# A change to a kernel

A Trainium2 kernel in raw Bass. Each change is traced through the code before it is run; then its result is given, and at the end why.

## The inputs

The reference program's inputs, by name, type and shape:

~~~text
x: float32 [100000, 64]
src: int32 [25000]
dst: int32 [25000]
edge_attr_16: float32 [25000, 16]
edge_attr_32: float32 [25000, 32]
edge_attr_4: float32 [25000, 4]
L0_gnn_W1: float32 [64, 80]
L0_gnn_W2: float32 [64, 64]
L0_gnn_attn: float32 [128]
L0_gnn_bias: float32 [64]
L1_gnn_w_l: float32 [3, 64, 64]
L1_gnn_b_l: float32 [3, 64]
L1_gnn_w_r: float32 [3, 64, 64]
L1_gnn_gamma: float32 [3, 64]
L1_gnn_beta: float32 [3, 64]
L1_gnn_w_res: float32 [64, 64]
L1_gnn_b_res: float32 [64]
L1_gnn_w_fc: float32 [64, 64]
L1_gnn_b_fc: float32 [64]
L2_gnn_W_msg: float32 [2, 132, 64]
L2_gnn_b_msg: float32 [2, 64]
L2_gnn_W_ih: float32 [2, 64, 192]
L2_gnn_W_hh: float32 [2, 64, 192]
L2_gnn_b_ih: float32 [2, 192]
L2_gnn_b_hh: float32 [2, 192]
L3_gnn_W1: float32 [160, 128]
L3_gnn_b1: float32 [128]
L3_gnn_W2: float32 [128, 64]
L3_gnn_b2: float32 [64]
L3_gnn_Wn: float32 [64, 64]
L3_gnn_bn: float32 [64]
~~~

## The kernel

This version passes the check below. Parts that the changes do not touch are left out, as marked.

~~~python
from contextlib import ExitStack
import concourse.bass as bass
from concourse import mybir
F32 = mybir.dt.float32
I32 = mybir.dt.int32
ALU = mybir.AluOpType
ACT = mybir.ActivationFunctionType
P = 128
D = 64
H = 2
COLS = 512
TILE = H * COLS
Q = COLS // P
B = 4
EPS = 1e-5
BIG = 1e30
OUTSIDE = 1 << 20
def build(nc, a, out):
    N = a["x"].shape[0]
    E = a["src"].shape[0]
    TM = -(-N // TILE)
    TE = -(-E // TILE)
    SLOTS = TE * TILE
    LAST_E = E - (TE - 1) * TILE
    LAST_P = LAST_E // Q
    assert LAST_E % Q == 0 and LAST_E <= COLS and N < OUTSIDE and N % 8 == 0
    norm = lambda l: [f"{s}{l}" for s in ("centred", "squared", "variance", "logvar", "rstd", "normed")]
    sage = lambda i: norm(1 + i) + [f"relu{i}", f"added{i}"] + (["residual_mm"] if i == 0 else [])
    gru = lambda r: [f"{s}{r}" for s in ("gate_r", "gate_z", "gate_n", "sig_r", "sig_z", "reset", "tanh",
                                         "diff", "scaled", "hidden")]
    save = lambda l: [f"turned_out{l}", f"rows_out{l}"]
    chain = (["turned_in", "x_in"] + norm(0) + sage(0) + sage(1) + sage(2) + norm(4) + gru(0) + gru(1)
             + ["summed"] + norm(5))
    saves = sum((save(l) for l in range(1, 7)), [])
    gather2 = ["turned_in", "turned_dst", "src_in", "x_in", "turned_edge", "edge_in"]
    PHASES = [
        ("main", TM, chain + norm(6) + save(7)),
        ("src", TE, chain + saves),
        ("d0", TE, gather2 + ["same", "hidden_mm", "small_slope", "leaky", "penalty", "logits", "max_before",
                              "new_weight", "max_step", "max_shift", "inv_degree", "decay_exp", "weight_exp",
                              "weighted", "inv_den", "mixed"] + norm(0) + save(1)),
        ("d1", TE, ["turned_in", "mean"] + sage(0) + save(2)),
        ("d2", TE, ["turned_in", "mean"] + sage(1) + save(3)),
        ("d3", TE, ["turned_in", "mean"] + sage(2) + norm(4) + save(4)),
        ("d4", TE, ["turned_in", "turned_edge", "times_degree", "message", "message_in", "reset_sum"] + gru(0)
         + save(5)),
        ("d5", TE, ["turned_in", "turned_edge", "times_degree", "message", "message_in", "reset_sum"] + gru(1)
         + ["summed"] + norm(5) + save(6)),
        ("d6", TE, gather2 + ["hidden_mm", "hidden_relu0", "hidden_relu1", "message", "mean"] + norm(6) + save(7)),
    ]
    tiles_of = {ph: tiles for ph, tiles, _ in PHASES}
    kind = lambda stage: stage.rstrip("0123456789")
    turn, turns, base, count = {}, {}, {}, {}
    for ph, tiles, stages in PHASES:
# ... lines 55 to 60 left out
    SCANS = [("d0", 4)] + [(f"d{k}", 1) for k in (1, 2, 3)] + [("d4", 2), ("d5", 2), ("d6", 1)]
    scan_base, n = {}, 0
    for ph, k in SCANS:
        scan_base[ph] = (n, k)
        n += 2 * k * TE
    def slot_uses(ph, b):
        return -(-(tiles_of[ph] - b) // B)
    LOADS = {"main": 1, "d0": 4, "d1": 3, "d2": 3, "d3": 4, "d4": 5, "d5": 6, "d6": 5}
    GATHERS = {"src": 8, "d0": 16, "d1": 8, "d2": 8, "d3": 8, "d4": 8, "d5": 8, "d6": 16}
    STORES = {"main": 1, "src": 6, "d0": 2, "d1": 2, "d2": 2, "d3": 2, "d4": 2, "d5": 2}
    KEEPS = {"d0": 4, "d1": 1, "d2": 1, "d3": 1, "d4": 1, "d5": 1}
    SCATTERS = {"d6": 8}
    def before(table, ph, b):
        v = 0
        for name, _, _ in PHASES:
            if name == ph:
                return v
            v += 16 * table.get(name, 0) * slot_uses(name, b)
        return v
    with ExitStack() as ctx:
        def sb(name, shape, dt=F32):
            return ctx.enter_context(nc.sbuf_tensor(name, shape, dt))
        def dram(name, shape, dt=F32):
            return nc.dram_tensor(name, shape, dt, kind="Internal").ap()
        def sem(name):
            return ctx.enter_context(nc.semaphore(name))
        S = {k: sem(k) for k in count}
# ... lines 88 to 90 left out
        kept = [sem(f"kept{b}") for b in range(B)]
        scattered = [sem(f"scattered{b}") for b in range(B)]
        carried, scanned = sem("carried"), sem("scanned")
# ... lines 94 to 110 left out
        def ring(name, cols=COLS, dt=F32):
            return [sb(f"{name}{b}", [P, cols], dt) for b in range(B)]
        rows, rows2, edges, rows_o = ring("rows"), ring("rows2"), ring("edges"), ring("rows_o")
        X, Y, Z, R, W = ring("X"), ring("Y"), ring("Z"), ring("R"), ring("W")
        XS, EF, AG, DN, DC, MSG = ring("XS"), ring("EF"), ring("AG"), ring("DN"), ring("DC"), ring("MSG")
        SAME, DEG = ring("SAME"), ring("DEG")
        MX = ring("MX", COLS + 1)
        IDS = ring("IDS", COLS + 1, I32)
        carry = sb("carry", [P, 1])
        PA = [ctx.enter_context(nc.psum_tensor(f"PA{b}", [P, COLS], F32)) for b in range(B)]
        PB = [ctx.enter_context(nc.psum_tensor(f"PB{b}", [P, COLS], F32)) for b in range(B)]
        NT = 10
# ... lines 123 to 139 left out
        bias = sb("bias", [P, 32])
        bcol = {n: bias[:, i:i + 1] for i, n in enumerate(cols)}
        NC = 8
# ... lines 143 to 156 left out
        def load_block(name, src, row=0, k=D):
            for h in range(H):
                weight_loads.append((wraw[h * D + row:h * D + row + k, names.index(name), h * D:h * D + src.shape[-1]],
                                     src))
# ... lines 161 to 199 left out
        def each_batch(eng, ph, body, peel=False):
            full = tiles_of[ph] // B * B
            if peel:
                body(0, B)
            with eng.Fori(B if peel else 0, full - B + 1, B) as t:
                body(t, B)
            if tiles_of[ph] > full:
                body(full, tiles_of[ph] - full)
        def halves(nb):
            cut = (nb + 1) // 2
            return [range(0, cut), range(cut, nb)][:min(nb, 2)]
        def batch_size(ph, t):
            return min(B, tiles_of[ph] - t) if isinstance(t, int) else B
        def wait(eng, ph, stage, t, b):
            k = kind(stage)
            eng.wait_ge(S[k], t * turns[ph, k] + (base[ph, k] + turn[ph, stage] * batch_size(ph, t) + b + 1))
        def wait_before(eng, ph, stage, t, b):
            k = kind(stage)
            v = base[ph, k] + turn[ph, stage] * B + b + 1 - turns[ph, k] * B
            assert v >= 0
            eng.wait_ge(S[k], t * turns[ph, k] + v)
        def wait_phase(eng, ph, stage):
            k = kind(stage)
            eng.wait_ge(S[k], base[ph, k] + turns[ph, k] * tiles_of[ph])
        def settle(eng):
            eng.sem_inc(passed, 1)
        def wait_loaded(eng, ph, t, b, k=None):
            k = LOADS[ph] if k is None else k
            eng.wait_ge(loaded[b], t * (4 * LOADS[ph]) + (before(LOADS, ph, b) + 16 * k))
        def wait_gathered(eng, ph, t, b):
            eng.wait_ge(gathered[b], t * (4 * GATHERS[ph]) + (before(GATHERS, ph, b) + 16 * GATHERS[ph]))
        def wait_stored(eng, ph, t, b, k):
            v = before(STORES, ph, b) + 16 * k
            if not isinstance(t, int) or t * 4 * STORES.get(ph, 0) + v > 0:
                eng.wait_ge(stored[b], t * (4 * STORES.get(ph, 0)) + v)
        def scan_place(ph, t, b, k):
            first, per = scan_base[ph]
            if ph == "d0":
                return first + 4 * (k // 2) * batch_size(ph, t) + 4 * b + 2 * (k % 2)
            return first + 2 * (per * b + k)
        def wait_scans(eng, ph, t, b, k):
            eng.wait_ge(scanned, t * (2 * scan_base[ph][1]) + (scan_place(ph, t, b, k - 1) + 2))
        n_id_loads = 3 * H + 1
        @block.tensor
        def _(pe):
# ... lines 245 to 255 left out
            mm(PB[2][:, 0:P], wat["w2"], centre[:, :], start=True, stop=True)
            mm(PB[2][:, P:P + NC], centre[:, :], bias[:, 0:NC], start=True, stop=True).then_inc(prep_pe, 1)
            pe.wait_ge(prep_dve, 2)
            def turn_in(ph, t, b, src, bank, order, stage):
                for q in range(Q):
                    o = bank[b][:, q * P:(q + 1) * P] if order == "any" else bank[b][:, q::Q]
                    last = nc.tensor.transpose(o, src[b][:, q * P:(q + 1) * P], ident[:, :])
                last.then_inc(S[kind(stage)], 1)
            def turn_out(ph, t, bs, st, order, level, after):
                for b in bs:
                    wait(pe, ph, after, t, b)
                    for q in range(Q):
                        i = st[b][:, q * P:(q + 1) * P] if order == "any" else st[b][:, q::Q]
                        last = nc.tensor.transpose(PB[b][:, q * P:(q + 1) * P], i, ident[:, :])
                    last.then_inc(S["turned_out"], 1)
            def variance(ph, t, bs, l):
                for b in bs:
                    wait(pe, ph, f"squared{l}", t, b)
                    mm(PB[b][:, :], mean_block[:, :], R[b][:, :], start=True, stop=True)\
                        .then_inc(S["variance"], 1)
            def product(ph, t, bs, bank, pairs, stage, waits):
                for b in bs:
                    for w in waits:
                        wait(pe, ph, w, t, b)
                    for k, (w, st) in enumerate(pairs):
                        last = mm(bank[b][:, :], w, st[b][:, :], start=(k == 0), stop=(k == len(pairs) - 1))
                    last.then_inc(S[kind(stage)], 1)
            def norm_of(ph, t, bs, l, pairs, waits):
                product(ph, t, bs, PA, pairs, f"centred{l}", waits)
                variance(ph, t, bs, l)
            def sage_layer(ph, t, bs, i, waits, mean):
                st = X if i == 0 else Y
                pairs = [(wc[f"wr{i}"], st)] + ([(wc[f"wl{i}"], AG)] if mean else [])
                norm_of(ph, t, bs, 1 + i, pairs, waits + (["mean"] if mean else []))
            def residual(ph, t, bs):
                product(ph, t, bs, PB, [(wat["wres"], X)], "residual_mm", ["logvar1"])
            def gates(ph, t, bs, r, st, waits, msg):
                m = lambda g: [(wat[f"ih_{g}{r}"], MSG)] if msg else []
                more = ["message_in"] if msg else []
                product(ph, t, bs, PA, [(wat[f"hh_r{r}"], st)] + m("r"), f"gate_r{r}", waits + more)
                product(ph, t, bs, PB, [(wat[f"hh_z{r}"], st)] + m("z"), f"gate_z{r}", [])
            def gates_n(ph, t, bs, r, st, msg):
                for b in bs:
                    wait(pe, ph, f"sig_r{r}", t, b)
                    last = mm(PA[b][:, :], wat[f"hh_n{r}"], st[b][:, :], start=True, stop=True)
                    if msg:
                        wait(pe, ph, f"sig_z{r}", t, b)
                        last = mm(PB[b][:, :], wat[f"ih_n{r}"], MSG[b][:, :], start=True, stop=True)
                    last.then_inc(S["gate_n"], 1)
            def chain_pe(ph, order, saving):
                def body(t, nb):
                    def out_of(level, bs, st, after):
                        if saving:
                            turn_out(ph, t, bs, st, order, level, after)
# ... lines 310 to 325 left out
                        sage_layer(ph, t, bs, 1, ["added0"], False)
                    for bs in halves(nb):
                        out_of(3, bs, Y, "added1")
                        sage_layer(ph, t, bs, 2, ["added1"], False)
                    for bs in halves(nb):
                        norm_of(ph, t, bs, 4, [(wc["wfc"], Y), (centre[:, :], X)], ["added2"])
                    for bs in halves(nb):
                        out_of(4, bs, X, "normed4")
                        gates(ph, t, bs, 0, X, ["normed4"] + ["rows_out4"] * saving, False)
                    for bs in halves(nb):
                        gates_n(ph, t, bs, 0, X, False)
                    for bs in halves(nb):
                        out_of(5, bs, Y, "hidden0")
                        gates(ph, t, bs, 1, Y, ["hidden0"] + ["rows_out5"] * saving, False)
                    for bs in halves(nb):
                        gates_n(ph, t, bs, 1, Y, False)
                    for bs in halves(nb):
                        norm_of(ph, t, bs, 5, [(centre[:, :], Y)], ["summed"])
                    if ph == "main":
                        for bs in halves(nb):
                            norm_of(ph, t, bs, 6, [(wc["wn"], X)], ["normed5"])
                    for bs in halves(nb):
                        out_of(6, bs, X, "normed5")
                        if ph == "main":
# ... lines 350 to 354 left out
            def pb_free(ph, t, b):
                wait_before(pe, ph, f"rows_out{level[ph]}", t, b)
            def phase_over(ph, lev):
                wait_phase(pe, ph, f"rows_out{lev}")
            def turn_edge_inputs(ph, t, nb):
                for b in range(nb):
                    wait_gathered(pe, ph, t, b)
                    pb_free(ph, t, b)
                    turn_in(ph, t, b, rows2, PB, "edge", "turned_dst")
                    turn_in(ph, t, b, rows, PA, "edge", "turned_in")
                for b in range(nb):
                    wait(pe, ph, "src_in", t, b)
                    wait_loaded(pe, ph, t, b)
                    turn_in(ph, t, b, edges, PA, "edge", "turned_edge")
            def d0(t, nb):
                turn_edge_inputs("d0", t, nb)
                for bs in halves(nb):
                    product("d0", t, bs, PA, [(wturned[:, 8, :], XS), (wturned[:, 9, :], EF)], "hidden_mm", ["edge_in"])
                for bs in halves(nb):
                    product("d0", t, bs, PB, [(att_f[:, :], Z), (att_r[:, :], W)], "logits", ["leaky", "x_in"])
                for bs in halves(nb):
                    norm_of("d0", t, bs, 0, [(centre[:, :], X), (wc["w2"], AG)], ["mixed"])
                for bs in halves(nb):
                    turn_out("d0", t, bs, X, "edge", 1, "normed0")
            phase_over("src", 6)
            each_batch(pe, "d0", d0)
            def turn_src(ph, t, bs):
                for b in bs:
                    wait_gathered(pe, ph, t, b)
                    wait_loaded(pe, ph, t, b)
                    turn_in(ph, t, b, rows, PA, "edge", "turned_in")
# ... lines 386 to 405 left out
            def gru_phase(ph, r):
                st = X if r == 0 else Y
                def body(t, nb):
                    for bs in halves(nb):
                        turn_src(ph, t, bs)
                        for b in bs:
                            pb_free(ph, t, b)
                            turn_in(ph, t, b, edges, PB, "edge", "turned_edge")
                    for bs in halves(nb):
                        for b in bs:
                            wait_scans(pe, ph, t, b, 2)
                        product(ph, t, bs, PA, [(wat[f"msg_s{r}"], AG), (wat[f"msg_d{r}"], W),
                                                (wat[f"msg_e{r}"], EF)], "message", ["times_degree"])
                    for bs in halves(nb):
                        gates(ph, t, bs, r, st, [], True)
                    for bs in halves(nb):
                        gates_n(ph, t, bs, r, st, True)
                    if r == 1:
                        for bs in halves(nb):
                            norm_of(ph, t, bs, 5, [(centre[:, :], Y)], ["summed"])
                    for bs in halves(nb):
                        if r == 1:
                            turn_out(ph, t, bs, X, "edge", 6, "normed5")
                        else:
                            turn_out(ph, t, bs, Y, "edge", 5, "hidden0")
                each_batch(pe, ph, body)
# ... lines 432 to 459 left out
        def _(act):
            fn = nc.scalar.activation
            def per_tile(ph, t, bs, stage, waits, op):
                for b in bs:
                    for w in waits:
                        wait(act, ph, w, t, b)
                    op(b).then_inc(S[kind(stage)], 1)
            def norm_of(ph, t, bs, l, bias_id=None):
                c = norm_bias[l if bias_id is None else bias_id]
                per_tile(ph, t, bs, f"squared{l}", [f"centred{l}"],
                         lambda b: fn(R[b][:, :], PA[b][:, :], ACT.Square, bias=bcent[:, c:c + 1]))
                per_tile(ph, t, bs, f"logvar{l}", [f"variance{l}"],
                         lambda b: fn(R[b][:, :], PB[b][:, :], ACT.Ln, bias=eps[:, :]))
                per_tile(ph, t, bs, f"rstd{l}", [f"logvar{l}"],
                         lambda b: fn(R[b][:, :], R[b][:, :], ACT.Exp, scale=-0.5))
            def sage_layer(ph, t, bs, i):
                norm_of(ph, t, bs, 1 + i)
                per_tile(ph, t, bs, f"relu{i}", [f"normed{1 + i}"],
                         lambda b: fn(Z[b][:, :], Z[b][:, :], ACT.Relu, bias=bcol[f"be{i}"], scale=bcol[f"g{i}"]))
            def gates(ph, t, bs, r, msg):
                per_tile(ph, t, bs, f"sig_r{r}", [f"gate_r{r}"],
                         lambda b: fn(R[b][:, :], PA[b][:, :], ACT.Sigmoid, bias=gate_b[:, 2 * r:2 * r + 1]))
                per_tile(ph, t, bs, f"sig_z{r}", [f"gate_z{r}"],
                         lambda b: fn(Z[b][:, :], PB[b][:, :], ACT.Sigmoid, bias=gate_b[:, 2 * r + 1:2 * r + 2]))
            def gates_n(ph, t, bs, r, msg):
                per_tile(ph, t, bs, f"tanh{r}", ["reset_sum" if msg else f"reset{r}"],
                         lambda b: fn(R[b][:, :], R[b][:, :], ACT.Tanh, bias=bcol[f"ih_n{r}"]))
            def rows_out(ph, t, bs, level, k):
                for b in bs:
                    wait(act, ph, f"turned_out{level}", t, b)
                    if ph == "d6":
                        if not (isinstance(t, int) and t == 0):
                            act.wait_ge(scattered[b], t * (4 * 8))
                    wait_stored(act, ph, t, b, k)
                    fn(rows_o[b][:, :], PB[b][:, :], ACT.Copy).then_inc(S["rows_out"], 1)
            act.wait_ge(prep_dve, 3)
            def log_exp_tables():
                nc.scalar.preload_act_table_set("natural_log_exp_and_others")
            def chain_act(ph, saving):
                def body(t, nb):
                    def out_of(level, bs):
                        if saving:
                            rows_out(ph, t, bs, level, level - 1)
                    for bs in halves(nb):
                        per_tile(ph, t, bs, "x_in", ["turned_in"], lambda b: fn(X[b][:, :], PA[b][:, :], ACT.Copy))
                    log_exp_tables()
                    for bs in halves(nb):
                        norm_of(ph, t, bs, 0)
                    for i in range(3):
                        for bs in halves(nb):
                            out_of(1 + i, bs)
                            sage_layer(ph, t, bs, i)
                    for bs in halves(nb):
                        norm_of(ph, t, bs, 4)
                    for r in range(2):
                        for bs in halves(nb):
                            out_of(4 + r, bs)
                            gates(ph, t, bs, r, False)
                        for bs in halves(nb):
                            gates_n(ph, t, bs, r, False)
                    log_exp_tables()
                    for bs in halves(nb):
                        norm_of(ph, t, bs, 5)
                    if ph == "main":
                        for bs in halves(nb):
                            norm_of(ph, t, bs, 6)
                    for bs in halves(nb):
                        out_of(6, bs)
                        if ph == "main":
                            rows_out(ph, t, bs, 7, 0)
                each_batch(act, ph, body)
            chain_act("main", False)
            chain_act("src", True)
            def edge_inputs(ph, t, nb, dst):
                per_tile(ph, t, range(nb), "src_in", ["turned_in"], lambda b: fn(XS[b][:, :], PA[b][:, :], ACT.Copy))
                for b in range(nb):
                    if ph == "d0" and not (isinstance(t, int) and t == 0):
                        act.wait_ge(kept[b], t * (4 * KEEPS[ph]) + (1 + before(KEEPS, ph, b)))
                    wait(act, ph, "turned_dst", t, b)
                    fn(dst[b][:, :], PB[b][:, :], ACT.Copy).then_inc(S["x_in"], 1)
                per_tile(ph, t, range(nb), "edge_in", ["turned_edge"], lambda b: fn(EF[b][:, :], PA[b][:, :], ACT.Copy))
            def d0(t, nb):
                log_exp_tables()
                edge_inputs("d0", t, nb, X)
                for bs in halves(nb):
                    per_tile("d0", t, bs, "weight_exp", ["new_weight"], lambda b: fn(R[b][:, :], R[b][:, :], ACT.Exp))
                    per_tile("d0", t, bs, "decay_exp", ["max_shift"], lambda b: fn(DC[b][:, :], DC[b][:, :], ACT.Exp))
                for bs in halves(nb):
                    norm_of("d0", t, bs, 0)
                for bs in halves(nb):
                    rows_out("d0", t, bs, 1, 0)
            each_batch(act, "d0", d0)
            def sage_phase(ph, i):
                def body(t, nb):
                    log_exp_tables()
                    for bs in halves(nb):
                        sage_layer(ph, t, bs, i)
                    if i == 2:
                        for bs in halves(nb):
                            norm_of(ph, t, bs, 4)
                    for bs in halves(nb):
                        rows_out(ph, t, bs, 4 if i == 2 else 2 + i, 0)
                each_batch(act, ph, body)
            for i in range(3):
                sage_phase(f"d{1 + i}", i)
            def gru_phase(ph, r):
                def body(t, nb):
                    for bs in halves(nb):
                        per_tile(ph, t, bs, "message_in", ["message"],
                                 lambda b: fn(MSG[b][:, :], PA[b][:, :], ACT.Copy))
                    for bs in halves(nb):
                        gates(ph, t, bs, r, True)
                    for bs in halves(nb):
                        gates_n(ph, t, bs, r, True)
                    if r == 1:
                        log_exp_tables()
                        for bs in halves(nb):
                            norm_of(ph, t, bs, 5)
                    for bs in halves(nb):
                        rows_out(ph, t, bs, 5 + r, 0)
                each_batch(act, ph, body)
            gru_phase("d4", 0)
            gru_phase("d5", 1)
            def d6(t, nb):
                log_exp_tables()
                edge_inputs("d6", t, nb, Y)
                for h, (bank, hid) in enumerate(((PA, Z), (PB, W))):
                    per_tile("d6", t, range(nb), f"hidden_relu{h}", ["hidden_mm"],
                             lambda b: fn(hid[b][:, :], bank[b][:, :], ACT.Relu, bias=b1col[:, :]))
                for bs in halves(nb):
                    norm_of("d6", t, bs, 6, "6d")
                for bs in halves(nb):
                    rows_out("d6", t, bs, 7, 0)
            each_batch(act, "d6", d6, peel=True)
        @block.vector
        def _(dve):
# ... lines 596 to 604 left out
            dve.wait_ge(id_steps, 1)
            v.tensor_scalar(mean_block[:, :], ones_block[:, :], 1.0 / D, None, ALU.mult).then_inc(id_steps, 1)
            dve.wait_ge(id_steps, 2)
            dve.wait_ge(zeroed, 2)
# ... lines 609 to 620 left out
            v.tensor_copy(wturned[:, Q:7, :], PB[0][:, 0:3 * P].rearrange("p (a b) -> p a b", a=3))
            v.tensor_tensor(wturned[:, 7, :], PB[0][:, 3 * P:4 * P], ident[:, :], ALU.add).then_inc(prep_dve, 1)
            dve.wait_ge(prep_pe, 2)
            v.tensor_copy(wcentred[:, 0:Q, :], PB[1][:, :].rearrange("p (a b) -> p a b", a=Q))
            v.tensor_copy(wcentred[:, Q:8, :], PA[2][:, :].rearrange("p (a b) -> p a b", a=Q))
            v.tensor_copy(wcentred[:, 8, :], PB[2][:, 0:P])
            v.tensor_copy(bcent[:, :], PB[2][:, P:P + NC]).then_inc(prep_dve, 1)
            for b in range(B):
                v.memset(edges[b][:, :], 0.0)
# ... lines 630 to 634 left out
            last.then_inc(prep_dve, 1)
            g = lambda n: ids[n][:, :]
            dve.wait_ge(ids_in, 16 * n_id_loads)
            dve.wait_ge(iota_done, 1)
            v.tensor_tensor(idf[:, :], g("dst_of"), g("dst_next"), ALU.is_equal)
            v.tensor_scalar(g("dst_row"), g("dst_of"), 0.0, None, ALU.max).then_inc(ids_ready, 1)
            dve.wait_ge(ids_ready, 1)
            v.scalar_tensor_tensor(g("put_row"), idf[:, :], float(OUTSIDE), g("dst_of"), ALU.mult, ALU.add)\
                .then_inc(ids_ready, 1)
            def norm_of(ph, t, bs, l, dst, bias_id=None):
                c = norm_bias[l if bias_id is None else bias_id]
                for b in bs:
                    wait(dve, ph, f"rstd{l}", t, b)
                    v.scalar_tensor_tensor(dst[b][:, :], PA[b][:, :], bcent[:, c:c + 1], R[b][:, :], ALU.add, ALU.mult)\
                        .then_inc(S["normed"], 1)
            def sage_layer(ph, t, bs, i):
                norm_of(ph, t, bs, 1 + i, Z)
                for b in bs:
                    wait(dve, ph, f"relu{i}", t, b)
                    if i == 0:
                        wait(dve, ph, "residual_mm", t, b)
                        op = v.scalar_tensor_tensor(Y[b][:, :], PB[b][:, :], bcol["bres"], Z[b][:, :], ALU.add, ALU.add)
                    else:
                        op = v.tensor_tensor(Y[b][:, :], Y[b][:, :], Z[b][:, :], ALU.add)
                    op.then_inc(S["added"], 1)
            def gates(ph, t, bs, r, msg):
                st = X if r == 0 else Y
                tmp = Y if r == 0 else W
                for b in bs:
                    wait(dve, ph, f"gate_n{r}", t, b)
                    v.scalar_tensor_tensor(R[b][:, :], PA[b][:, :], bcol[f"hh_n{r}"], R[b][:, :], ALU.add, ALU.mult)\
                        .then_inc(S["reset"], 1)
                if msg:
                    for b in bs:
                        wait(dve, ph, f"reset{r}", t, b)
                        v.tensor_tensor(R[b][:, :], PB[b][:, :], R[b][:, :], ALU.add).then_inc(S["reset_sum"], 1)
                for b in bs:
                    wait(dve, ph, f"tanh{r}", t, b)
                    v.tensor_tensor(tmp[b][:, :], st[b][:, :], R[b][:, :], ALU.subtract).then_inc(S["diff"], 1)
                for b in bs:
                    wait(dve, ph, f"diff{r}", t, b)
                    v.tensor_tensor(tmp[b][:, :], tmp[b][:, :], Z[b][:, :], ALU.mult).then_inc(S["scaled"], 1)
                for b in bs:
                    wait(dve, ph, f"scaled{r}", t, b)
                    v.tensor_tensor(Y[b][:, :], tmp[b][:, :], R[b][:, :], ALU.add).then_inc(S["hidden"], 1)
            def sum_x(ph, t, bs):
                for b in bs:
                    wait(dve, ph, "hidden1", t, b)
                    v.tensor_tensor(Y[b][:, :], Y[b][:, :], X[b][:, :], ALU.add).then_inc(S["summed"], 1)
            def chain_dve(ph):
                def body(t, nb):
# ... lines 686 to 705 left out
            v.tensor_scalar(idf[:, :], g("src_map"), 0.0, None, ALU.is_equal)
            v.tensor_scalar(idf2[:, :], g("slot1"), float(SLOTS), None, ALU.add).then_inc(ids_ready, 1)
            dve.wait_ge(ids_ready, 3)
            v.tensor_tensor(idf2[:, :], idf2[:, :], idf[:, :], ALU.mult).then_inc(ids_ready, 1)
            dve.wait_ge(ids_ready, 4)
            v.scalar_tensor_tensor(g("src_slot"), g("src_map"), -1.0, idf2[:, :], ALU.add, ALU.add)
            v.tensor_scalar(g("dst_slot"), g("dst_map"), -1.0, 0.0, ALU.add, ALU.max).then_inc(ids_ready, 1)
            chain_dve("src")
            def scan(ph, t, b, k, dst, decay, data, op0=ALU.mult, op1=ALU.add, shift=0):
                per = scan_base[ph][1]
                last = COLS - 1 + shift
                for h in range(H):
                    r, other = slice(h * D, h * D + D), slice((1 - h) * D, (1 - h) * D + D)
                    from_ = dst[(b - 1) % B] if h == 0 else dst[b]
                    n = scan_place(ph, t, b, k) + h
                    if not (isinstance(t, int) and t * 2 * per + n == 0):
                        dve.wait_ge(scanned, t * (2 * per) + n)
                    v.tensor_copy(carry[r, :], from_[other, last:last + 1]).then_inc(carried, 1)
                    dve.wait_ge(carried, t * (2 * per) + (n + 1))
                    v.tensor_tensor_scan(dst[b][r, shift:shift + COLS], decay[b][r, :], data(b)[r, :], carry[r, :],
                                         op0, op1).then_inc(scanned, 1)
            def d0(t, nb):
                ph = "d0"
                for b in range(nb):
                    wait_loaded(dve, ph, t, b)
                    if not (isinstance(t, int) and t == 0):
                        dve.wait_ge(kept[b], t * (4 * KEEPS[ph]) + 1)
                    v.tensor_tensor(SAME[b][:, :], IDS[b][:, 0:COLS], IDS[b][:, 1:COLS + 1], ALU.is_equal)\
                        .then_inc(S["same"], 1)
                for b in range(nb):
                    wait(dve, ph, "hidden_mm", t, b)
                    wait(dve, ph, "x_in", t, b)
                    v.tensor_scalar(Z[b][:, :], PA[b][:, :], 0.01, None, ALU.mult).then_inc(S["small_slope"], 1)
                    v.scalar_tensor_tensor(W[b][:, :], X[b][:, :], 0.01, X[b][:, :], ALU.mult, ALU.max)
                    wait(dve, ph, "small_slope", t, b)
                    v.tensor_tensor(Z[b][:, :], PA[b][:, :], Z[b][:, :], ALU.max).then_inc(S["leaky"], 1)
                    wait(dve, ph, "same", t, b)
                    v.tensor_scalar(R[b][:, :], SAME[b][:, :], -1.0, BIG, ALU.add, ALU.mult).then_inc(S["penalty"], 1)
                for b in range(nb):
                    wait(dve, ph, "logits", t, b)
                    wait(dve, ph, "penalty", t, b)
                    scan(ph, t, b, 0, MX, R, lambda b: PB[b], ALU.add, ALU.max, shift=1)
                    wait_scans(dve, ph, t, b, 1)
                    for h in range(H):
                        r, other = slice(h * D, h * D + D), slice((1 - h) * D, (1 - h) * D + D)
                        from_ = MX[(b - 1) % B] if h == 0 else MX[b]
                        last = v.tensor_copy(MX[b][r, 0:1], from_[other, COLS:COLS + 1])
                    last.then_inc(S["max_before"], 1)
                    v.tensor_tensor(R[b][:, :], PB[b][:, :], MX[b][:, 1:COLS + 1], ALU.subtract)\
                        .then_inc(S["new_weight"], 1)
                    wait(dve, ph, "max_before", t, b)
                    v.tensor_tensor(DC[b][:, :], MX[b][:, 0:COLS], MX[b][:, 1:COLS + 1], ALU.subtract)\
                        .then_inc(S["max_step"], 1)
                    wait(dve, ph, "max_step", t, b)
                    v.tensor_scalar(DC[b][:, :], DC[b][:, :], 0.0, None, ALU.min).then_inc(S["max_shift"], 1)
                    scan(ph, t, b, 1, DEG, SAME, lambda b: ones)
                    wait_scans(dve, ph, t, b, 2)
                    v.reciprocal(MSG[b][:, :], DEG[b][:, :]).then_inc(S["inv_degree"], 1)
                for b in range(nb):
                    wait(dve, ph, "decay_exp", t, b)
                    v.tensor_tensor(DC[b][:, :], DC[b][:, :], SAME[b][:, :], ALU.mult)
                    wait(dve, ph, "weight_exp", t, b)
                    v.tensor_tensor(Z[b][:, :], R[b][:, :], XS[b][:, :], ALU.mult).then_inc(S["weighted"], 1)
                    wait(dve, ph, "weighted", t, b)
                    scan(ph, t, b, 2, DN, DC, lambda b: R[b])
                    scan(ph, t, b, 3, AG_n, DC, lambda b: Z[b])
                    wait_scans(dve, ph, t, b, 4)
                    v.reciprocal(W[b][:, :], DN[b][:, :]).then_inc(S["inv_den"], 1)
                    wait(dve, ph, "inv_den", t, b)
                    v.tensor_tensor(AG[b][:, :], AG_n[b][:, :], W[b][:, :], ALU.mult).then_inc(S["mixed"], 1)
                for bs in halves(nb):
                    norm_of(ph, t, bs, 0, X)
            AG_n = Y
            each_batch(dve, "d0", d0)
            def gather_scan(ph, t, bs, invert):
                for b in bs:
                    wait_loaded(dve, ph, t, b)
                    wait(dve, ph, "turned_in", t, b)
                    scan(ph, t, b, 0, AGS, SAME, lambda b: PA[b])
                    if invert:
                        wait_scans(dve, ph, t, b, 1)
                        v.tensor_tensor(AG[b][:, :], AGS[b][:, :], DEG[b][:, :], ALU.mult).then_inc(S["mean"], 1)
            AGS = DN
            def sage_phase(ph, i):
                def body(t, nb):
                    for bs in halves(nb):
                        gather_scan(ph, t, bs, True)
                    for bs in halves(nb):
                        sage_layer(ph, t, bs, i)
                    if i == 2:
                        for bs in halves(nb):
                            norm_of(ph, t, bs, 4, X)
                each_batch(dve, ph, body)
# ... lines 799 to 824 left out
            def d6(t, nb):
                for b in range(nb):
                    wait_loaded(dve, "d6", t, b)
                    wait(dve, "d6", "message", t, b)
                    scan("d6", t, b, 0, AGS, SAME, lambda b: PA[b])
                    wait_scans(dve, "d6", t, b, 1)
                    v.tensor_tensor(AG[b][:, :], AGS[b][:, :], DEG[b][:, :], ALU.mult).then_inc(S["mean"], 1)
                for bs in halves(nb):
                    norm_of("d6", t, bs, 6, X, "6d")
            each_batch(dve, "d6", d6)
        @block.sync
        def _(sp):
            dma = nc.sync.dma_start
            FW = TE * 8 + 1
# ... lines 839 to 845 left out
            def node_rows(n):
                first = min(n * TILE, N - TILE) if isinstance(n, int) else n * TILE
                return bass.ds(first, TILE)
            def load_nodes(t, b):
                dma(rows[b][:, :], a["x"][node_rows(t + b), :].rearrange("(p j) f -> p (j f)", p=P))\
                    .then_inc(loaded[b], 16)
# ... lines 852 to 865 left out
            def store_nodes(t, b):
                wait(sp, "main", "rows_out7", t, b)
                if isinstance(t, int) and t + b == TM - 1:
                    for c in range(B):
                        sp.wait_ge(stored[c], 16 * (slot_uses("main", c) - (c == b)))
                dma(out[node_rows(t + b), :].rearrange("(p j) f -> p (j f)", p=P), rows_o[b][:, :])\
                    .then_inc(stored[b], 16)
# ... lines 873 to 886 left out
            def tile_rows(n):
                return bass.ds(n * P, P)
            def store_level(ph, t, b, level, order):
                wait(sp, ph, f"rows_out{level}", t, b)
                settle(sp)
                if order == "any":
                    to = table[level][bass.ds((t + b) * TILE + SLOTS, TILE), :]
                    dma(to.rearrange("(p j) f -> p (j f)", p=P), rows_o[b][:, :]).then_inc(stored[b], 16)
                else:
                    for h in range(H):
                        to = table[level][bass.ds((t + b) * TILE + h * COLS, COLS), :]
                        dma(to.rearrange("(p q) f -> p q f", q=Q),
                            rows_o[b][:, :].rearrange("p (q h f) -> p q h f", h=H, q=Q)[:, :, h, :]).then_inc(stored[b], 16)
            def src_stores(t, nb):
                for level in range(1, 7):
                    for b in range(nb):
                        store_level("src", t, b, level, "any")
            each_batch(sp, "src", src_stores)
            def load_edges(t, b, attr):
                w = attr.shape[1]
                to = edges[b][:, :].rearrange("p (q h f) -> p q h f", h=H, q=Q)
                short = isinstance(t, int) and t + b == TE - 1
                for h in range(H):
                    if short:
                        from_ = attr[(TE - 1) * TILE:E, :].rearrange("(p q) f -> p q f", q=Q)
                        dma(to[0:LAST_P, :, h, 0:w], from_).then_inc(loaded[b], 16)
                    else:
                        from_ = attr[bass.ds((t + b) * TILE + h * COLS, COLS), :].rearrange("(p q) f -> p q f", q=Q)
                        dma(to[:, :, h, 0:w], from_).then_inc(loaded[b], 16)
            def d0(t, nb):
# ... lines 917 to 924 left out
                for b in range(nb):
                    for what, buf, stage in ((same_d, SAME, "same"), (degree_d, DEG, "inv_degree"),
                                             (inv_degree_d, MSG, "inv_degree"), (state[1], X, "normed0")):
                        wait(sp, "d0", stage, t, b)
                        settle(sp)
                        dma(what[tile_rows(t + b), :], buf[b][:, :]).then_inc(kept[b], 16)
                    store_level("d0", t, b, 1, "edge")
            wait_phase(sp, "src", "turned_out6")
            sp.wait_ge(prep_dve, 3)
            each_batch(sp, "d0", d0)
            def phase(ph, loads, attr, level, keep):
                after = {2: "added0", 3: "added1", 4: "normed4", 5: "hidden0", 6: "normed5"}.get(level)
                def body(t, nb):
                    for b in range(nb):
                        wait_before(sp, ph, f"turned_out{level}", t, b)
                        if keep is not None:
                            settle(sp)
                            sp.wait_ge(kept[b], t * (4 * KEEPS[ph]) + (1 + before(KEEPS, ph, b)))
                        settle(sp)
                        for from_, buf in loads:
# ... lines 945 to 947 left out
                    if keep is not None:
                        for b in range(nb):
                            wait(sp, ph, after, t, b)
                            settle(sp)
                            dma(state[level][tile_rows(t + b), :], keep[b][:, :]).then_inc(kept[b], 16)
                            store_level(ph, t, b, level, "edge")
                each_batch(sp, ph, body)
            def phase_over(ph, level):
                wait_phase(sp, ph, f"turned_out{level}")
                for b in range(B):
                    sp.wait_ge(kept[b], 1 + before(KEEPS, ph, b) + 16 * KEEPS[ph] * slot_uses(ph, b))
            phase_over("d0", 1)
            phase("d1", [(state[1], X), (same_d, SAME), (inv_degree_d, DEG)], None, 2, Y)
# ... lines 961 to 973 left out
        def _(gp):
# ... lines 975 to 989 left out
            def stage_ids(t, b, first, per, pairs):
                for k, (to, name) in enumerate(pairs):
                    g.tensor_copy(to, ids[name][:, bass.ds((t + b) * 8, 8)]).then_inc(staged, 1)
                gp.wait_ge(staged, t * per + (first + per * (b + 1)))
                settle(gp)
            def at(idx, k):
                return bass.IndirectOffsetOnAxis(ap=idx[:, k:k + 1], axis=0)
# ... lines 997 to 999 left out
            def put(t, nb):
                for b in range(nb):
                    if not (isinstance(t, int) and t == 0):
                        gp.wait_ge(map_put[b], t * (4 * 8))
                    stage_ids(t, b, 0, 2, [(gi[b][:, 0:8], "put_row"), (gv[b][:, 0:8], "slot1")])
                    for k in range(8):
                        g.indirect_dma_start(node_slot, at(gi[b], k), gv[b][:, k:k + 1], None,
                                             bounds_check=N - 1, oob_is_err=False).then_inc(map_put[b], 16)
# ... lines 1008 to 1024 left out
            def gather_tile(ph, sources, first, t, b):
                per = len(sources)
                if not (isinstance(t, int) and t * 4 * GATHERS[ph] + before(GATHERS, ph, b) == 0):
                    gp.wait_ge(gathered[b], t * (4 * GATHERS[ph]) + before(GATHERS, ph, b))
                wait_before(gp, ph, "turned_in", t, b)
                stage_ids(t, b, first, per, [(gi[b][:, 8 * k:8 * k + 8], s[0]) for k, s in enumerate(sources)])
                for k, (name, from_, to, order) in enumerate(sources):
                    for j in range(8):
                        c = j if order == "any" else (j % Q) * H + j // Q
                        g.indirect_dma_start(to[b][:, c * D:c * D + D], None, from_, at(gi[b], 8 * k + j))\
                            .then_inc(gathered[b], 16)
            def gathers(ph, sources, first):
                def body(t, nb):
                    for b in range(nb):
                        gather_tile(ph, sources, first, t, b)
                each_batch(gp, ph, body, peel=(ph == "src"))
# ... lines 1041 to 1045 left out
            def table_ready(level, ph):
                for b in range(B):
                    gp.wait_ge(stored[b], before(STORES, ph, b) + 16 * STORES[ph] * slot_uses(ph, b))
# ... lines 1049 to 1053 left out
            PER = 3
            def last_gather(t, b, n):
                gp.wait_ge(gathered[b], t * (4 * GATHERS["d6"]) + (before(GATHERS, "d6", b)))
                wait_before(gp, "d6", "turned_in", t, b)
                for k, (name, from_, to, order) in enumerate(sources):
                    g.tensor_copy(gi[b][:, 8 * k:8 * k + 8], ids[name][:, bass.ds((t + b) * 8, 8)]).then_inc(staged, 1)
                gp.wait_ge(staged, n)
                settle(gp)
                for k, (name, from_, to, order) in enumerate(sources):
                    for j in range(8):
                        c = (j % Q) * H + j // Q
                        g.indirect_dma_start(to[b][:, c * D:c * D + D], None, from_, at(gi[b], 8 * k + j))\
                            .then_inc(gathered[b], 16)
            def last_scatter(t, b, n):
                if not (isinstance(t, int) and t == 0):
                    gp.wait_ge(scattered[b], t * (4 * 8))
                g.tensor_copy(gv[b][:, 0:8], ids["put_row"][:, bass.ds((t + b) * 8, 8)]).then_inc(staged, 1)
                gp.wait_ge(staged, n)
                wait(gp, "d6", "rows_out7", t, b)
                settle(gp)
                for j in range(8):
                    c = (j % Q) * H + j // Q
                    g.indirect_dma_start(out, at(gv[b], j), rows_o[b][:, c * D:c * D + D], None,
                                         bounds_check=N - 1, oob_is_err=False).then_inc(scattered[b], 16)
# ... lines 1078 to 1081 left out
            def last_batch(t):
                for b in range(B):
                    last_gather(t + B, b, t * PER + (s0 + 2 * (b + 1)))
                for b in range(B):
                    last_scatter(t, b, t * PER + (s0 + 2 * B + b + 1))
# ... lines 1087 to 1099 left out
def kernel(**inputs):
    import numpy as np
    import concourse.bacc as bacc
    from concourse.bass_utils import run_bass_kernel_spmd
    nc = bacc.Bacc("TRN2", target_bir_lowering=False, num_devices=1)
    arrays = {name: np.ascontiguousarray(x) for name, x in inputs.items()}
    aps = {name: nc.dram_tensor(f"in_{name}", x.shape, mybir.dt.from_np(x.dtype), kind="ExternalInput").ap()
           for name, x in arrays.items()}
    out = nc.dram_tensor("out", arrays["x"].shape, mybir.dt.from_np(arrays["x"].dtype), kind="ExternalOutput").ap()
    build(nc, aps, out)
    result = run_bass_kernel_spmd(nc, [{f"in_{name}": x for name, x in arrays.items()}], core_ids=[0])
    return result.results[0]["out"]
~~~

## The check

Each version is built for the chip and then run in the instruction-level simulator with its race detector on. The run must end, and the outputs must be finite and agree with the reference within bounds. A version can fail by a data race, a semaphore race, a deadlock, NaN or inf, wrong values, a read of memory that it has not written, or a refusal by the build. The simulator fills memory that was never written with NaN and refuses most reads of bytes that still belong to an earlier tile.

## Change 1, to the kernel above

~~~diff
--- before.py
+++ after.py
@@ -25,7 +25,7 @@
     LAST_P = LAST_E // Q
     assert LAST_E % Q == 0 and LAST_E <= COLS and N < OUTSIDE and N % 8 == 0
     norm = lambda l: [f"{s}{l}" for s in ("centred", "squared", "variance", "logvar", "rstd", "normed")]
-    sage = lambda i: norm(1 + i) + [f"relu{i}", f"added{i}"] + (["residual_mm"] if i == 0 else [])
+    sage = lambda i: norm(1 + i) + [f"scaled_norm{i}", f"added{i}"] + (["residual_mm", "relu"] if i == 0 else [])
     gru = lambda r: [f"{s}{r}" for s in ("gate_r", "gate_z", "gate_n", "sig_r", "sig_z", "reset", "tanh",
                                          "diff", "scaled", "hidden")]
     save = lambda l: [f"turned_out{l}", f"rows_out{l}"]
@@ -37,8 +37,8 @@
         ("main", TM, chain + norm(6) + save(7)),
         ("src", TE, chain + saves),
         ("d0", TE, gather2 + ["same", "hidden_mm", "small_slope", "leaky", "penalty", "logits", "max_before",
-                              "new_weight", "max_step", "max_shift", "inv_degree", "decay_exp", "weight_exp",
-                              "weighted", "inv_den", "mixed"] + norm(0) + save(1)),
+                              "new_weight", "max_step", "max_shift", "log_degree", "inv_degree", "decay_exp", "weight_exp",
+                              "weighted", "log_den", "inv_den", "mixed"] + norm(0) + save(1)),
         ("d1", TE, ["turned_in", "mean"] + sage(0) + save(2)),
         ("d2", TE, ["turned_in", "mean"] + sage(1) + save(3)),
         ("d3", TE, ["turned_in", "mean"] + sage(2) + norm(4) + save(4)),
@@ -332,12 +332,10 @@
                     for bs in halves(nb):
                         out_of(4, bs, X, "normed4")
                         gates(ph, t, bs, 0, X, ["normed4"] + ["rows_out4"] * saving, False)
-                    for bs in halves(nb):
                         gates_n(ph, t, bs, 0, X, False)
                     for bs in halves(nb):
                         out_of(5, bs, Y, "hidden0")
                         gates(ph, t, bs, 1, Y, ["hidden0"] + ["rows_out5"] * saving, False)
-                    for bs in halves(nb):
                         gates_n(ph, t, bs, 1, Y, False)
                     for bs in halves(nb):
                         norm_of(ph, t, bs, 5, [(centre[:, :], Y)], ["summed"])
@@ -418,7 +416,6 @@
                                                 (wat[f"msg_e{r}"], EF)], "message", ["times_degree"])
                     for bs in halves(nb):
                         gates(ph, t, bs, r, st, [], True)
-                    for bs in halves(nb):
                         gates_n(ph, t, bs, r, st, True)
                     if r == 1:
                         for bs in halves(nb):
@@ -474,8 +471,6 @@
                          lambda b: fn(R[b][:, :], R[b][:, :], ACT.Exp, scale=-0.5))
             def sage_layer(ph, t, bs, i):
                 norm_of(ph, t, bs, 1 + i)
-                per_tile(ph, t, bs, f"relu{i}", [f"normed{1 + i}"],
-                         lambda b: fn(Z[b][:, :], Z[b][:, :], ACT.Relu, bias=bcol[f"be{i}"], scale=bcol[f"g{i}"]))
             def gates(ph, t, bs, r, msg):
                 per_tile(ph, t, bs, f"sig_r{r}", [f"gate_r{r}"],
                          lambda b: fn(R[b][:, :], PA[b][:, :], ACT.Sigmoid, bias=gate_b[:, 2 * r:2 * r + 1]))
@@ -515,7 +510,6 @@
                         for bs in halves(nb):
                             out_of(4 + r, bs)
                             gates(ph, t, bs, r, False)
-                        for bs in halves(nb):
                             gates_n(ph, t, bs, r, False)
                     log_exp_tables()
                     for bs in halves(nb):
@@ -545,6 +539,21 @@
                     per_tile("d0", t, bs, "weight_exp", ["new_weight"], lambda b: fn(R[b][:, :], R[b][:, :], ACT.Exp))
                     per_tile("d0", t, bs, "decay_exp", ["max_shift"], lambda b: fn(DC[b][:, :], DC[b][:, :], ACT.Exp))
                 for bs in halves(nb):
+                    for b in bs:
+                        wait_scans(act, "d0", t, b, 2)
+                        if not (isinstance(t, int) and t == 0):
+                            act.wait_ge(kept[b], t * (4 * KEEPS["d0"]) + 1)
+                        fn(MSG[b][:, :], DEG[b][:, :], ACT.Ln).then_inc(S["log_degree"], 1)
+                    per_tile("d0", t, bs, "inv_degree", ["log_degree"],
+                             lambda b: fn(MSG[b][:, :], MSG[b][:, :], ACT.Exp, scale=-1.0))
+                for bs in halves(nb):
+                    for b in bs:
+                        wait_scans(act, "d0", t, b, 3)
+                        wait(act, "d0", "logits", t, b)
+                        fn(W[b][:, :], DN[b][:, :], ACT.Ln).then_inc(S["log_den"], 1)
+                    per_tile("d0", t, bs, "inv_den", ["log_den"],
+                             lambda b: fn(W[b][:, :], W[b][:, :], ACT.Exp, scale=-1.0))
+                for bs in halves(nb):
                     norm_of("d0", t, bs, 0)
                 for bs in halves(nb):
                     rows_out("d0", t, bs, 1, 0)
@@ -569,7 +578,6 @@
                                  lambda b: fn(MSG[b][:, :], PA[b][:, :], ACT.Copy))
                     for bs in halves(nb):
                         gates(ph, t, bs, r, True)
-                    for bs in halves(nb):
                         gates_n(ph, t, bs, r, True)
                     if r == 1:
                         log_exp_tables()
@@ -650,12 +658,22 @@
             def sage_layer(ph, t, bs, i):
                 norm_of(ph, t, bs, 1 + i, Z)
                 for b in bs:
-                    wait(dve, ph, f"relu{i}", t, b)
+                    wait(dve, ph, f"normed{1 + i}", t, b)
+                    v.tensor_scalar(Z[b][:, :], Z[b][:, :], bcol[f"g{i}"], bcol[f"be{i}"], ALU.mult, ALU.add)\
+                        .then_inc(S["scaled_norm"], 1)
+                if i == 0:
+                    for b in bs:
+                        wait(dve, ph, f"scaled_norm{i}", t, b)
+                        v.tensor_scalar(Z[b][:, :], Z[b][:, :], 0.0, bcol["bres"], ALU.max, ALU.add)\
+                            .then_inc(S["relu"], 1)
+                for b in bs:
                     if i == 0:
+                        wait(dve, ph, "relu", t, b)
                         wait(dve, ph, "residual_mm", t, b)
-                        op = v.scalar_tensor_tensor(Y[b][:, :], PB[b][:, :], bcol["bres"], Z[b][:, :], ALU.add, ALU.add)
+                        op = v.tensor_tensor(Y[b][:, :], PB[b][:, :], Z[b][:, :], ALU.add)
                     else:
-                        op = v.tensor_tensor(Y[b][:, :], Y[b][:, :], Z[b][:, :], ALU.add)
+                        wait(dve, ph, f"scaled_norm{i}", t, b)
+                        op = v.scalar_tensor_tensor(Y[b][:, :], Z[b][:, :], 0.0, Y[b][:, :], ALU.max, ALU.add)
                     op.then_inc(S["added"], 1)
             def gates(ph, t, bs, r, msg):
                 st = X if r == 0 else Y
@@ -760,7 +778,6 @@
                     v.tensor_scalar(DC[b][:, :], DC[b][:, :], 0.0, None, ALU.min).then_inc(S["max_shift"], 1)
                     scan(ph, t, b, 1, DEG, SAME, lambda b: ones)
                     wait_scans(dve, ph, t, b, 2)
-                    v.reciprocal(MSG[b][:, :], DEG[b][:, :]).then_inc(S["inv_degree"], 1)
                 for b in range(nb):
                     wait(dve, ph, "decay_exp", t, b)
                     v.tensor_tensor(DC[b][:, :], DC[b][:, :], SAME[b][:, :], ALU.mult)
@@ -769,8 +786,8 @@
                     wait(dve, ph, "weighted", t, b)
                     scan(ph, t, b, 2, DN, DC, lambda b: R[b])
                     scan(ph, t, b, 3, AG_n, DC, lambda b: Z[b])
+                for b in range(nb):
                     wait_scans(dve, ph, t, b, 4)
-                    v.reciprocal(W[b][:, :], DN[b][:, :]).then_inc(S["inv_den"], 1)
                     wait(dve, ph, "inv_den", t, b)
                     v.tensor_tensor(AG[b][:, :], AG_n[b][:, :], W[b][:, :], ALU.mult).then_inc(S["mixed"], 1)
                 for bs in halves(nb):
~~~

### Trace

1. The hunks, in order:
   - `sage`: `relu{i}` becomes `scaled_norm{i}`, plus one `relu` for i == 0.
   - d0 stages: adds `log_degree` and `log_den`.
   - PE `chain_pe` and `gru_phase`: `gates_n` joins the half loop of `gates` (PA, PB, `gate_n`).
   - ACT `sage_layer`: loses the Relu on Z.
   - ACT chain and `gru_phase`: the same merge (R, Z, `tanh`).
   - ACT d0: gains Ln/Exp on DEG→MSG and DN→W, with `log_degree`, `inv_degree`, `log_den`, `inv_den`.
   - DVE `sage_layer`: scale, relu and add on Z, Y, PB.
   - DVE d0: loses two reciprocals, and the `mixed` loop is split off.

2. Names and counts. `kind` strips trailing digits, so `scaled_norm0..2` share S["scaled_norm"], distinct from "scaled". "relu" is its own kind with one turn in main, src and d1. `hidden_relu0` has kind "hidden_relu", so there is no clash. Three more semaphore kinds are added; the listed kinds stay below the 256 on the core, of which some are reserved. The lines that fill `turn` and `base` are left out, but both come from the PHASES lists. In the chain, `scaled_norm` must run layer-major: in main with nb = 4, `scaled_norm1` at b = 2 waits for base + 4 + 3. The printed PE and ACT issue layers outermost. The body of `chain_dve` is left out. The old `normed` and `added` counts already demand layer-major order there, and the new increments sit between them in the same function.

3. Merged GRU, does it cycle? For half {0,1}, PE issues gate_r and gate_z for 0 and 1, then waits `sig_r` for 0. ACT issues sig_r and sig_z for that half, then waits `reset0`. DVE reset waits `gate_n0` for 0, which PE issues after sig_r. No wait points at half {2,3}. PE's `gates` for {2,3} then waits `normed4` and, in src, `rows_out4`. ACT issues `out_of(4, {2,3})` after tanh of {0,1}, which needs only DVE reset of {0,1}. `rows_out4` waits `turned_out4`, which PE issues just before those gates. No cycle.

4. Merged r = 1 in src: PE `out_of(5, {0,1})` waits hidden0 of 0 and 1, and ACT `rows_out5` for {0,1} comes after tanh of {2,3}. `wait_stored` with k = 4 asks for levels 1 to 4 of that slot, and SP stores level 4 for all b before level 5. This closes.

5. Merged GRU, data. `gates_n` writes PA[b] after `wait(pe, ph, f"sig_r{r}", t, b)`, so ACT's read of that bank is over. With msg, PB[b] is written after `sig_z{r}`. Z from sig_z is read by DVE `scaled`, behind `tanh{r}`, which ACT issues later than sig_z of the same b. The Trainium skill's PSUM page states that the ScalarE queue is strict FIFO. Per-kind order stays 0,1,2,3, as the counts require.

6. Merge in d4 and d5: `message_in` for both halves precedes the first `gates` on ACT, and PE issues `message` for both halves before its gates. DVE's `gru_phase` body is left out. Its `gates` helper with msg does reset, then reset_sum, then waits tanh. ACT tanh of {0,1} waits reset_sum of {0,1}, needing only gate_n of {0,1}. That helper adds no wait on the other half.

7. Does removing ACT's Relu drop an ordering? It made ACT wait for `normed`, which reads R[b] and PA[b]. The next ACT write of R[b] is `squared` of the next layer. It waits `centred`, whose PE product waits `added{i}`, which DVE increments after reading them. After layer 2, `norm_of(ph, t, bs, 4, ...)` waits "added2". In d1, ACT `rows_out2` waits `turned_out2`, which waits `added0`; the next batch is later still. This closes in each phase.

8. New DVE arithmetic. `scaled_norm` forms Z·g + be with two `[P,1]` pointer scalars, both slices of the F32 `bias`, so the shared-dtype rule holds. For i = 0, `relu` gives max(Z,0) + bres, and then PB is added: equal to the old sum. For i > 0, max(Z,0) + Y equals the old sum. Each in-place step waits for its predecessor: `normed`, `scaled_norm`, `relu`. Only one tensor operand of the i = 0 add is in PSUM. PB[b] holds the residual behind `wait(dve, ph, "residual_mm", t, b)`. The next variance product into PB comes after `added0` through centred and squared.

9. Z against the other engines: sig_z (ACT) writes Z only after gate_z, which PE issues after `normed4`, later on DVE than the last add that reads Z. In d4, gate_z follows `message`, which follows DVE's `times_degree`. No overlap.

10. d0 scan counts. Per batch of 4, t = 0: scan_place(k=1, b) = 4b + 2, so `wait_scans(act, .., 2)` asks 4b + 4, both halves of DEG. For k = 3 it asks 16 + 4b + 2, both halves of DN. At b = 3 these are 16 and 30. At t = 4 the loop adds 32, equal to 4 tiles × 8. A short batch uses `batch_size` for the 16. The split DVE loop still issues scans 2 and 3 per b, so `n` matches, and all increments of `scanned` come from DVE in order.

11. d0 cycle test. ACT issues weight_exp and decay_exp for both halves, waiting only on DVE's third loop, where the scans of DEG also are. `log_degree` then needs DEG scans that wait on nothing of ACT's later work. DVE's fourth loop needs only decay_exp and weight_exp. `log_den` needs DN scans from that loop. DVE's fifth loop needs `inv_den`. The sequence is acyclic. Leaving `inv_den` in the fourth loop would also have resolved; the split changes only overlap.

12. MSG and DEG. ACT overwrites MSG[b] in the next batch: could SP's DMA still read it? At t = 4 the wait is 4·16 + 1 = 65, which is four DMAs of 16 above the initial 1 that `before(KEEPS)` plus 1 expects. All four have landed. DEG[b] is rewritten by DVE after its own kept wait for `same`. SP's copy of DEG waits `inv_degree`, now from ACT, which follows ACT's read and the DEG scan. The d1 load over DEG comes after `phase_over("d0", 1)`.

13. W and DN. PE reads W in the logits product, and ACT's Ln writes W behind `wait(act, "d0", "logits", t, b)`. DVE wrote W before `leaky`, on which logits waits. DVE's `mixed` waits `inv_den`. The next batch's W write and DN scan are on DVE after that wait, so ACT's read of DN and writes of W are over. W[b] between logits and `inv_den` has no other user in the printed d0.

14. Y as AG_n and the split loop. Y[b] is held longer, until `mixed` in the fifth loop. The carry copy for b reads Y[(b-1)%4], and nothing else in d0 writes Y. AG[b] is overwritten after PE's previous centred0, since DVE waited `rstd0`. PB of the logits is overwritten by variance0 only after squared0, centred0 and `mixed`.

15. Values. Could Ln meet zero? DEG follows SAME·state + 1, so it is at least 1. DN is a sum rescaled to the running maximum, whose own term is exp(0) = 1, so it stays near or above 1. exp(-ln x) then equals 1/x up to table error. The skill measures exp at up to 165 ULP, about 2e-5 relative; the exact bound of the check is not printed. Ln and Exp share `natural_log_exp_and_others`, preloaded at the start of d0. Copy is in every set.

16. Forecast. The riskiest new access is ACT's Ln into W[b], still a PE operand in the same batch; the `logits` wait closes it. The new write of MSG is closed by the kept wait of 65 at t = 4. No fault stands. What remains is the omitted DVE bodies and the approximation error, so the expected result is a pass.

Verdict before the run: it passes the check (chance of passing: 88 in 100).

### Result

The version passed the check.

## Why change 1 passed

A near version failed with a data race:

~~~text
RaceCondition: Single-core race (core 0)
READ(Y3) without proper synchronization with prior op WRITE(Y3) which is DVE instruction #2970, but this READ is only synchronized with DVE instructions through #2969.
[cut]
~~~

From that version to this one:

~~~diff
--- before.py
+++ after.py
@@ -788,4 +788,5 @@
                     scan(ph, t, b, 3, AG_n, DC, lambda b: Z[b])
                 for b in range(nb):
+                    wait_scans(dve, ph, t, b, 4)
                     wait(dve, ph, "inv_den", t, b)
                     v.tensor_tensor(AG[b][:, :], AG_n[b][:, :], W[b][:, :], ALU.mult).then_inc(S["mixed"], 1)
~~~

The likeliest break was DVE's read of `AG_n[b]`, which is `Y[b]`, in the split loop. The code forms `AG[b]` from `AG_n[b]` and `W[b]`. `wait(dve, ph, "inv_den", t, b)` covers W, but its chain through ACT starts at `wait_scans(act, "d0", t, b, 3)`, the DN scans. It says nothing of `scan(ph, t, b, 3, AG_n, DC, ...)`.

At t = 0, b = 3 the DN wait asks for `scanned` of 30. The two Y scans carry it to 31 and 32, and `wait_scans(dve, ph, t, b, 4)` asks for 32.

The near version lacks only that line. In its full batch, slots 0 to 2 are covered by the `scanned` waits of later scans. Slot 3's second-half scan has no later scan to wait on it, which matches `READ(Y3)` against the write #2970. The last write covered, #2969, is likely the carry copy, met through `carried`. The message does not name the source lines.

The deciding rule comes from the message and the code: DVE program order does not complete the earlier write. The Trainium skill's VectorE page agrees that a same-engine read-after-write needs a semaphore.

ACT's reads of DEG and DN have their own scan waits. Its write of W waits on `logits`, and its write of MSG waits on `kept`.

On a chip. No chip run of this version is shown, and a pass in the simulator leaves that open.

The trace in hindsight. The forecast was right, but the deciding read was never closed. Step 10 counts the scans correctly, yet steps 13 and 14 never tie the `mixed` read of Y to `wait_scans(dve, ph, t, b, 4)`. Step 16 names W as riskiest instead.

Step 11 is false: "would also have resolved; the split changes only overlap". In one loop DVE would wait for `inv_den` of slot 0 before scanning DN of slot 1. ACT issues `inv_den` of slot 0 only after `log_den` of slot 1, which needs that scan. That is a cycle (not run).

Steps 2 and 6 lean on left-out DVE bodies. The pass settles those doubts and step 15's precision doubt for the simulator only.

To carry over. When a DVE loop is split and the inverse moves to ACT, check that the consumer still waits for the last scan of each tensor it reads, since a wait through the other engine may cover only the denominator. Check also whether half-batch grouping on ACT makes the split necessary to avoid a cycle.
